# A change to a kernel

A Trainium2 kernel in raw Bass. Each change is traced through the code before it is run; then its result is given, and at the end why.

## The inputs

From the reference program:

~~~python
kernel_name = 'mk_sandwich_d1_jaxref_r4_ac2704'
_drawn_inputs = setup_inputs
def setup_inputs(seed: int=0):
    np.random.seed(seed)
    _w = jnp.asarray
    def _L0_attn_setup():
        import jax, jax.numpy as jnp
        import numpy as np
        DIM = 256
        HEADS = 16
        EPS = 1e-12
        key = jax.random.key(seed)
        ks = jax.random.split(key, 6)
        b, n, dim, h = (2, 512, DIM, HEADS)
        x = jax.random.normal(ks[0], (b, n, dim), dtype=jnp.float32)
        w_qkv = jax.random.normal(ks[1], (3 * dim, dim), dtype=jnp.float32) / np.sqrt(dim)
        w_out = jax.random.normal(ks[2], (dim, dim), dtype=jnp.float32) / np.sqrt(dim)
        b_out = jax.random.normal(ks[3], (dim,), dtype=jnp.float32) * 0.02
        norm_g = jnp.ones((1, h, 1, 1), dtype=jnp.float32)
        norm_b = jnp.zeros((1, h, 1, 1), dtype=jnp.float32)
        return {'x': x, 'w_qkv': w_qkv, 'w_out': w_out, 'b_out': b_out, 'norm_g': norm_g, 'norm_b': norm_b}
    _L0_attn_in = _L0_attn_setup()
    def _L0_ffn_setup():
        import jax, jax.numpy as jnp
        import numpy as np
        B, SEQ, DIM = (2, 1024, 256)
        E, S = (8, 128)
        HID = 4 * DIM
        SCALE = DIM ** 0.5
        def rmsnorm(x, gamma):
            n = jnp.linalg.norm(x, axis=-1, keepdims=True)
            return x / jnp.maximum(n, 1e-12) * SCALE * gamma
        key = jax.random.key(seed)
        ks = jax.random.split(key, 4)
        w_init = lambda k, shape: jax.random.normal(k, shape, dtype=jnp.float32) * 0.02
        return {'x': jax.random.normal(ks[0], (B, SEQ, DIM), dtype=jnp.float32), 'norm_gamma': jnp.ones((DIM,), jnp.float32), 'slot_norm_gamma': jnp.ones((DIM,), jnp.float32), 'slot_embeds': jax.random.normal(ks[1], (E, S, DIM), dtype=jnp.float32), 'w1': w_init(ks[2], (E, DIM, HID)), 'b1': jnp.zeros((E, HID), jnp.float32), 'w2': w_init(ks[3], (E, HID, DIM)), 'b2': jnp.zeros((E, DIM), jnp.float32)}
    _L0_ffn_in = _L0_ffn_setup()
    _d = {'L0_attn_x': _L0_attn_in['x'], 'L0_attn_w_qkv': _L0_attn_in['w_qkv'], 'L0_attn_w_out': _L0_attn_in['w_out'], 'L0_attn_b_out': _L0_attn_in['b_out'], 'L0_attn_norm_g': _L0_attn_in['norm_g'], 'L0_attn_norm_b': _L0_attn_in['norm_b'], 'L0_ffn_norm_gamma': _L0_ffn_in['norm_gamma'], 'L0_ffn_slot_norm_gamma': _L0_ffn_in['slot_norm_gamma'], 'L0_ffn_slot_embeds': _L0_ffn_in['slot_embeds'], 'L0_ffn_w1': _L0_ffn_in['w1'], 'L0_ffn_b1': _L0_ffn_in['b1'], 'L0_ffn_w2': _L0_ffn_in['w2'], 'L0_ffn_b2': _L0_ffn_in['b2']}
    _x0 = _d['L0_attn_x']
    _d['L0_attn_x'] = jax.random.normal(jax.random.fold_in(jax.random.key(seed), 1), (8, 512, 256), dtype=_x0.dtype)
    del _x0
    return _d
def setup_inputs(seed=0):
    import zlib
    import numpy as np
    out = dict(_drawn_inputs(seed))
    spreads = {'L0_attn_norm_g': (1.0, 0.2),
     'L0_attn_norm_b': (0.0, 0.1),
     'L0_ffn_norm_gamma': (1.0, 0.2),
     'L0_ffn_slot_norm_gamma': (1.0, 0.2),
     'L0_ffn_b1': (0.0, 0.1),
     'L0_ffn_b2': (0.0, 0.1)}
    factors = {'L0_attn_b_out': 4.533}
    for name, (base, spread) in spreads.items():
        noise = np.random.default_rng([zlib.crc32(name.encode()), seed]).standard_normal(out[name].shape)
        drawn = base * np.exp(spread * noise) if base else spread * noise
        out[name] = jnp.asarray(drawn.astype(out[name].dtype))
    for name, factor in factors.items():
        out[name] = (out[name] * factor).astype(out[name].dtype)
    return out
~~~

## The kernel

This version passes the check below. Parts that the changes do not touch are left out, as marked.

~~~python
from contextlib import ExitStack
import concourse.bass as bass
from concourse import mybir
from concourse.bass import ds
F32 = mybir.dt.float32
F32R = mybir.dt.float32r
ALU = mybir.AluOpType
ACT = mybir.ActivationFunctionType
AX = mybir.AxisListType
def attention_then_soft_moe(nc, x, wqkv_t, wout_t, bout, norm_g, norm_b, gamma, slot_gamma,
                            slots_in, w1, b1, w2, b2, identity, head_mask, head_pick, out):
    P = 128
    B, N, D = x.shape
    E, _, HID = w1.shape
    S = slots_in.shape[1]
    NT = N // P
    KD = D // P
    KH = HID // P
    HALVES = 2
    EH = E // HALVES
# ... lines 21 to 39 left out
    with ExitStack() as ctx:
# ... lines 41 to 46 left out
        ident = sb("ident", [P, P])
# ... lines 48 to 50 left out
        zero_col = sb("zero_col", [P, 1])
# ... lines 52 to 67 left out
        both = ctx.enter_context(ExitStack())
# ... lines 69 to 81 left out
        with ExitStack() as scope:
# ... lines 83 to 100 left out
            xn = sb("xn", [P, NT, D])
            xn_r = sb("xn_r", [P, 2, NT, D], F32R)
            xnT_r = sb("xnT_r", [P, 2, KD, N], F32R)
# ... lines 104 to 109 left out
            mask = sb("mask", [P, P])
# ... lines 111 to 120 left out
            heads = sb("heads", [P, KD, 2, P])
# ... lines 122 to 127 left out
        with ExitStack() as scope:
            sb = sb_in(scope)
            disp_r = [sb("disp_r0", [P, 2, NT, EH * S], F32R)]
            disp = sb("disp", [P, RING, N])
            y_r = sb("y_r", [P, 2, NT, D], F32R)
            disp_r.append(sb("disp_r1", [P, 2, NT, EH * S], F32R))
# ... lines 134 to 166 left out
        bank = [ctx.enter_context(nc.psum_tensor(f"bank{i}", [P, 512], F32)) for i in range(8)]
# ... lines 168 to 202 left out
        half_normed = sem("half_normed")
        half_hi = sem("half_hi")
        half_split = sem("half_split")
# ... lines 206 to 210 left out
        xn_ready = sem("xn_ready")
        xn_hi = sem("xn_hi")
        xn_split = sem("xn_split")
        xnT_in_psum = sem("xnT_in_psum")
        xnT_hi = sem("xnT_hi")
        xnT_split = sem("xnT_split")
        gram_in_psum = sem("gram_in_psum")
        gram_hi = sem("gram_hi")
        gram_split = sem("gram_split")
# ... lines 220 to 224 left out
        heads_ready = sem("heads_ready")
# ... lines 226 to 304 left out
        N_WARM = 11
        PAIRS = B // 2
        ROUND_AT = [4, 6, 10, 12]
        REST_AT = [5, 7, 12, 14]
        SUM_AT, MEAN_AT, CENTRE_AT = (3, 4), 5, (6, 8)
        BEGUN = 3
        OUT_ROW_AT = [(B - 3, 3), (B - 3, 5), (B - 2, 1), (B - 2, 3), (B - 2, 5), (B - 1, 1), (B - 1, 3), (B - 1, 5)]
        def attention_finished(eng):
            eng.wait_ge(proj_ready, B)
            eng.wait_ge(snT_ready, KD * HALVES)
        def last_front_finished(eng):
            eng.wait_ge(heads_in_psum, B)
# ... lines 317 to 322 stand in the diff
            return disp0[:, m % RING // 2, m % 2, :] if is_batch(b, 0) else disp[:, m % RING, :]
        def dispatch_cols(b, m):
            return [(neg_max0 if is_batch(b, 0) else neg_max)[:, m:m + 1],
                    (z_disp0 if is_batch(b, 0) else z_disp)[:, m:m + 1],
                    (rz_disp0 if is_batch(b, 0) else rz_disp)[:, m:m + 1]]
        def weights_finished(eng):
            eng.wait_ge(slots_ready, B * HALVES * KD)
            eng.wait_ge(comb_exp, B * E)
            for r in range(RING):
                eng.wait_ge(comb_stored[r], 16 * B * E // RING)
        def experts_finished(eng):
            eng.wait_ge(eo_steps, E * HALVES * KH)
# ... lines 335 to 346 left out
        def rest_of_eo(eng, b, u, h):
# ... lines 348 to 351 left out
            es = slice(h * EH, (h + 1) * EH)
            eng.tensor_tensor(eo_r[u][:, 1, es, 0:D], eo_rows(b)[:, es], eo_r[u][:, 0, es, 0:D].bitcast(F32),
                              ALU.subtract).then_inc(eor_split[h], 1)
# ... lines 355 to 358 left out
        def _(sp):
# ... lines 360 to 364 left out
            sp.dma_start(ident[:], identity).then_inc(ident_loaded, 16)
# ... lines 366 to 372 left out
            sp.dma_start(mask[:], head_mask).then_inc(consts_loaded, 16)
# ... lines 374 to 474 left out
        def _(pool):
            for k in range(KD):
                pool.wait_ge(wout_summed, k + 1)
                nc.gpsimd.tensor_scalar(woutT[:, k, :], woutT[:, k, :], w_mean[:, k:k + 1], None, ALU.subtract)\
                    .then_inc(wout_centred, 1)
            pool.wait_ge(bout_summed, 1)
            nc.gpsimd.tensor_scalar(bout_bc[:], bout_bc[:], b_mean[:], None, ALU.subtract).then_inc(bout_centred, 1)
            pool.wait_ge(se_step, 4)
            for h in range(HALVES):
                for n in range(h * EH, (h + 1) * EH):
                    last = nc.gpsimd.tensor_scalar(se[:, n, :], se[:, n, :], se_scale[:, n:n + 1], 1.0,
                                                   ALU.mult, ALU.mult)
                last.then_inc(se_normed, 1)
            def normalise_dispatch(b, m):
                pool.wait_ge(disp_inv, b * E + m + 1)
                alone(pool)
                nc.gpsimd.tensor_scalar(dispatch(b, m), dispatch(b, m), dispatch_cols(b, m)[2], 1.0,
                                        ALU.mult, ALU.mult).then_inc(disp_normed, 1)
            def rest_of_y(b, k):
# ... lines 494 to 496 left out
                nc.gpsimd.tensor_tensor(y_r[:, 1, :, cols], y_of(b)[:, :, cols], y_r[:, 0, :, cols].bitcast(F32),
                                        ALU.subtract).then_inc(y_split, 1)
            def centre_out_rows(j):
                pool.wait_ge(w2_summed, j + 1)
                nc.gpsimd.tensor_scalar(w2_raw[:, j, :], w2_raw[:, j, :], w2_mean[:, j:j + 1], None, ALU.subtract)\
                    .then_inc(w2_centred, 1)
            def weights_of(b, centre=False):
                for m in range(E):
                    if m in (4, 6):
                        rest_of_y(b, m // 2 - 2)
                    normalise_dispatch(b, m)
                    if centre and (b, m) in OUT_ROW_AT:
                        centre_out_rows(OUT_ROW_AT.index((b, m)))
            weights_of(0)
            with pool.Fori(1, B - 3) as b:
                weights_of(b)
            for b in range(B - 3, B):
                weights_of(b, centre=True)
        @block.tensor
# ... lines 516 to 538 stand in the diff
                        if first and m == 0 and n == len(steps) // 2:
                            pe.wait_ge(xn_split, 1)
                        last = pe.matmul(bank[2][:, m * D:(m + 1) * D], xn_r[:, i, t, m * P:(m + 1) * P],
                                         xn_r[:, j, t, :], start=(n == 0), stop=(n == len(steps) - 1))
                last.then_inc(gram_in_psum, 1)
            def gram_times_k(b):
                pe.wait_ge(gram_split, b + 1)
                pe.wait_ge(wqkv_split, 2)
                pe.wait_ge(qT_ready, b * KD + 1)
                steps = [(k, i, j) for k in range(KD) for i, j in PASSES]
                for m in range(KD):
                    for n, (k, i, j) in enumerate(steps):
                        last = pe.matmul(bank[0][:, m * D:(m + 1) * D], gram_r[:, i, k, m * P:(m + 1) * P],
                                         wqkv_r[:, j, k, D:2 * D], start=(n == 0), stop=(n == len(steps) - 1))
                last.then_inc(gk_in_psum, 1)
            def head_products(b):
                pe.wait_ge(gk_split, b + 1)
                steps = [(k, i, j) for k in range(KD) for i, j in PASSES]
# ... lines 557 to 563 stand in the diff
            def value_sums(b):
                for h in range(KD):
                    for k in range(KD):
                        last = pe.matmul(bank[3][:, h:h + 1],
                                         wqkvT[:, k, 2 * D + h * P:2 * D + (h + 1) * P], xsum[:, k:k + 1],
                                         start=(k == 0), stop=(k == KD - 1))
                last.then_inc(sums_in_psum, 1)
            def queries(b):
                pe.wait_ge(xnT_split, b + 1)
                pe.wait_ge(wqkv_split, 1)
                steps = [(k, i, j) for k in range(KD) for i, j in PASSES]
                for h in range(KD):
                    for n, (k, i, j) in enumerate(steps):
                        last = pe.matmul(bank[h][:, :], wqkv_r[:, i, k, h * P:(h + 1) * P], xnT_r[:, j, k, :],
                                         start=(n == 0), stop=(n == len(steps) - 1))
                    last.then_inc(qT_in_psum, 1)
            def gram_times_q(b, first, second):
                pe.wait_ge(heads_ready, b + 1)
                if not first:
                    pe.wait_ge(oT_split, b)
                    pe.wait_ge(snT_ready, KD if second else KD * HALVES)
                for h in range(KD):
                    last = pe.matmul(bank[4 + h][:, :], heads[:, h, 0, :], qT[:, h, :], start=True, stop=True)
                last.then_inc(gq_in_psum, 1)
            def outputs(b, first):
                if not first:
                    pe.wait_ge(proj_ready, b)
                for t in range(NT):
                    for h in range(KD):
                        at = (t % 2) * D + h * P
                        last = pe.matmul(bank[6 + t // 2][:, at:at + P], qT[:, h, t * P:(t + 1) * P],
                                         heads[:, h, 1, :], start=True, stop=True)
                last.then_inc(o_in_psum, 1)
            def norms(b):
                pe.wait_ge(qGq_ready, b + 1)
                for t in range(NT):
                    for h in range(KD):
                        at = (t * KD + h) * HPT
                        last = pe.matmul(bank[3][:, at:at + HPT], qGq[:, h, t * P:(t + 1) * P], head_sel[:],
                                         start=True, stop=True)
                last.then_inc(norm_in_psum, 1)
            def transpose_o(b):
                pe.wait_ge(o_scaled, b + 1)
                for h in range(KD):
                    for t in range(NT):
                        last = pe.transpose(bank[4 + h][:, t * P:(t + 1) * P], o_tok[:, t, h * P:(h + 1) * P], ident[:])
# ... lines 610 to 620 left out
            def transpose_slots(h):
                pe.wait_ge(se_normed, h + 1)
                pe.wait_ge(oT_split, h + 1)
                for k in range(KD):
                    for e in range(EH):
                        last = pe.transpose(bank[4 + k][:, e * S:(e + 1) * S],
                                            se[:, h * EH + e, k * P:(k + 1) * P], ident[:])
                    last.then_inc(seT_in_psum, 1)
            def attention(b, front=True, back=True, first_back=False, second_back=False, before_y=False):
                if front:
                    transpose_xn(b, not back)
                    gram_of_x(b, not back)
                if back:
                    gram_times_q(b - 1, first_back, second_back)
                    outputs(b - 1, first_back)
                    norms(b - 1)
                if front:
                    queries(b)
                if front:
                    gram_times_k(b)
                if back:
# ... lines 642 to 647 stand in the diff
                if back:
                    projection(b - 1)
            pe.wait_ge(se_step, 1)
            for _ in range(N_WARM):
                pe.matmul(bank[7][:, 0:P], ones_f[:], ones_f[:], start=True, stop=True)
            pe.wait_ge(ident_loaded, 16)
            attention(0, back=False)
            pe.wait_ge(consts_loaded, 16 * N_CONSTS)
            attention(1, first_back=True)
            transpose_slots(0)
            attention(2, second_back=True)
            transpose_slots(1)
            with pe.Fori(3, B - 1) as b:
                attention(b)
            def transpose_y(b, u, first=False, to=6):
# ... lines 663 to 667 left out
                for k in range(KD):
# ... lines 669 to 672 left out
                    for t in range(NT):
                        last = pe.transpose(bank[to + k][:, t * P:(t + 1) * P], y[:, u, t, k * P:(k + 1) * P], ident[:])
# ... lines 675 to 685 left out
            def transpose_dispatch(b, m, first=False):
# ... lines 687 to 689 left out
                for t in range(NT):
                    last = pe.transpose(bank[2 + m % 2][:, t * S:(t + 1) * S], dispatch(b, m)[:, t * P:(t + 1) * P],
                                        ident[:])
                last.then_inc(dispT_in_psum, 1)
            fill_steps = [(t, i, j) for t in range(NT) for i, j in PASSES]
            def fill_slots(b, h, k, part, first=False):
                if part == 0:
                    pe.wait_ge(disp_split, b * E + (h + 1) * EH)
# ... lines 698 to 707 left out
            def transpose_min(b, last=False):
# ... lines 709 to 711 left out
                for t in range(NT):
                    done = pe.transpose(bank[6][:, t * P:(t + 1) * P], run_min[:, t * P:(t + 1) * P], ident[:])
# ... lines 714 to 830 left out
            def combine(b, u, last=False):
# ... lines 832 to 836 left out
                for m, t in order:
                    if t == 0 and m % EH == 0:
                        pe.wait_ge(eor_split[m // EH], b + 1)
# ... lines 840 to 861 left out
        def _(sc):
            act_fn = nc.scalar.activation
            def square_slots(begin, end):
                sc.wait_ge(se_loaded, 16)
                for e in range(begin, end):
                    if e:
                        sc.wait_ge(se_squared, e)
                    act_fn(se_sq[:], se[:, e, :], ACT.Square, bias=zero_col[:], accum_out=se_sum[:, e:e + 1])\
                        .then_inc(se_squared, 1)
            def root_slots():
                sc.wait_ge(se_squared, E)
                act_fn(se_scale[:], se_sum[:], ACT.Sqrt, bias=zero_col[:]).then_inc(se_rooted, 1)
            def round_slots(h):
                for k in range(KD):
                    sc.wait_ge(seT_in_psum, h * KD + k + 1)
                    act_fn(snT[:, 0, k, h * EH * S:(h + 1) * EH * S], bank[4 + k][:, :], ACT.Copy,
                           scale=both_gam[:, k:k + 1]).then_inc(snT_hi, 1)
            def root_first():
                half = NT // 2
                sc.wait_ge(half_aggr, 1)
                act_fn(rstd[:, 0:half], mv[:, 0:half, 1], ACT.Sqrt, bias=eps_ln[:]).then_inc(half_std, 1)
                sc.wait_ge(x_aggr, 1)
                act_fn(rstd[:, half:NT], mv[:, half:NT, 1], ACT.Sqrt, bias=eps_ln[:]).then_inc(x_std, 1)
            def round_first():
                half = NT // 2
                sc.wait_ge(half_normed, 1)
                act_fn(xn_r[:, 0, 0:half], xn[:, 0:half], ACT.Copy).then_inc(half_hi, 1)
                sc.wait_ge(xn_ready, 1)
                act_fn(xn_r[:, 0, half:NT], xn[:, half:NT], ACT.Copy).then_inc(xn_hi, 1)
            def root_x(b):
                sc.wait_ge(x_aggr, b + 1)
                act_fn(rstd[:], mv[:, :, 1], ACT.Sqrt, bias=eps_ln[:]).then_inc(x_std, 1)
            def round_xn(b):
# ... lines 895 to 907 stand in the diff
                if not first:
                    sc.wait_ge(gk_in_psum, b)
                act_fn(gram_r[:, 0], bank[2][:, :].rearrange("p (k d) -> p k d", k=KD), ACT.Copy)\
                    .then_inc(gram_hi, 1)
            def round_gk(b, first):
                if not first:
                    sc.wait_ge(heads_in_psum, b)
                sc.wait_ge(gk_in_psum, b + 1)
                act_fn(gk_r[:, 0], bank[0][:, :].rearrange("p (k d) -> p k d", k=KD), ACT.Copy).then_inc(gk_hi, 1)
            def keep_qT(b, h, first):
                if not first:
                    sc.wait_ge(o_in_psum, b)
                    sc.wait_ge(qGq_ready, b)
                sc.wait_ge(qT_in_psum, b * KD + h + 1)
                act_fn(qT[:, h, :], bank[h][:, :], ACT.Copy).then_inc(qT_ready, 1)
            def root_norm(b):
                sc.wait_ge(norm_clamped, b + 1)
                act_fn(nrm[:], nrm[:], ACT.Sqrt, bias=zero_col[:]).then_inc(norm_rooted, 1)
            def round_oT(b, first):
                if not first:
                    sc.wait_ge(proj_in_psum, b)
                for h in range(KD):
                    sc.wait_ge(oT_in_psum, b * KD + h + 1)
                    alone(sc)
                    act_fn(oT_r[:, 0, h, :], bank[4 + h][:, :], ACT.Identity, bias=vb[:, ds(b % 2, 1), h:h + 1]
                           .rearrange("p a c -> p (a c)")).then_inc(oT_hi, 1)
            def square_proj(b, first=False, begin=0, end=NT):
# ... lines 935 to 938 left out
                for t in range(begin, end):
                    if t:
                        sc.wait_ge(p_squared, b * NT + t)
                    act_fn(squares[:], proj[:, t, :], ACT.Square, bias=zero_col[:], accum_out=proj_sq[:, t:t + 1])\
                        .then_inc(p_squared, 1)
            def root_proj(b, first=False):
# ... lines 945 to 947 left out
                act_fn(rstd2[:], proj_sq[:], ACT.Sqrt, bias=eps_ln[:], scale=1.0 / D).then_inc(p_std, 1)
            def square_x2(b, begin, end):
                for t in range(begin, end):
# ... lines 951 to 958 left out
                    act_fn(squares[:], proj[:, t, :], ACT.Square, scale=-1.0,
                           bias=mv_x[:, ds(at, 1), 0:1].rearrange("p a c -> p (a c)"),
                           accum_out=x2_sq[:, ds(at, 1)]).then_inc(x2_squared, 1)
            def mean_out_weights():
                sc.wait_ge(wout_loaded, 16)
                for k in range(KD):
                    act_fn(w_row[:, k, :], woutT[:, k, :], ACT.Copy, scale=1.0 / D, accum_out=w_mean[:, k:k + 1])\
                        .then_inc(wout_summed, 1)
            def mean_out_bias():
                sc.wait_ge(consts_loaded, 16 * N_CONSTS)
                act_fn(w_row[:, KD, :], bout_bc[:], ACT.Copy, scale=1.0 / D, accum_out=b_mean[:])\
                    .then_inc(bout_summed, 1)
            def attention(b, front=True, following=True, back=True, end=True, first_back=False, first_end=False,
                          before_y=False):
                if before_y:
                    root_x2(0, B // 2)
                if front:
                    round_xnT(b, not back)
                if front and not back:
                    sc.wait_ge(wkv_loaded, 16)
                    act_fn(wqkv_r[:, 0, :, D:3 * D], wqkvT[:, :, D:3 * D], ACT.Copy).then_inc(wqkv_hi, 1)
                if end:
# ... lines 981 to 993 stand in the diff
                    root_norm(b - 1)
                if end and back:
                    square_x2(b - 2, 2, 3)
                if front:
                    keep_qT(b, 0, not back)
                if end and back:
                    square_x2(b - 2, 3, 4)
                if front:
                    keep_qT(b, 1, not back)
                if front and not back:
                    root_x(1)
# ... lines 1005 to 1013 stand in the diff
                    round_yT(0, first=True, at=0)
                if first_back:
                    sc.wait_ge(wout_centred, KD)
                    act_fn(wout_r[:, 0], woutT[:], ACT.Copy).then_inc(wout_hi, 1)
                if following and back:
                    round_xn(b + 1)
            def round_yT(b, first=False, at=6):
                for k in range(KD):
                    sc.wait_ge(yT_in_psum, b * KD + k + 1)
                    if k == 0 and not first:
                        sc.wait_ge(logits_in_psum, b * E)
                    act_fn(yT_r[:, 0, k, :], bank[at + k][:, :], ACT.Copy).then_inc(yT_hi, 1)
            def root_x2(begin, end):
                sc.wait_ge(x2_squared, end * NT)
                cols = slice(begin * NT, end * NT)
                act_fn(roots[:, 0, cols], x2_sq[:, cols], ACT.Sqrt, bias=eps_ln[:], scale=1.0 / D)
                act_fn(roots[:, 1, cols], x2_sq[:, cols], ACT.Sqrt, bias=zero_col[:], scale=1.0 / D)\
                    .then_inc(y_rooted, 1)
            sc.wait_ge(consts_set, 1)
            act_fn(warm[:], zero_col[:], ACT.Sqrt, bias=zero_col[:])
# ... lines 1034 to 1036 left out
            act_fn(wqkv_r[:, 0, :, 0:D], wqkvT[:, :, 0:D], ACT.Copy).then_inc(wqkv_hi, 1)
            attention(0, back=False, end=False)
            attention(1, end=False, first_back=True)
# ... lines 1040 to 1045 left out
            def round_y(b, k, first=False):
# ... lines 1047 to 1053 left out
                act_fn(y_r[:, 0, :, cols], y_of(b)[:, :, cols], ACT.Copy).then_inc(y_hi, 1)
            def exp_dispatch(b, m, first):
# ... lines 1056 to 1059 left out
                act_fn(dispatch(b, m), neg_logits(b, m), ACT.Exp, bias=least, scale=-1.0,
                       accum_out=total).then_inc(disp_exp, 1)
            def round_dispatch(b, m, first):
                sc.wait_ge(dispT_in_psum, b * E + m + 1)
                h = m // EH
                if m % EH == 0 and not first:
# ... lines 1066 to 1068 left out
                elif m == EH:
                    attention_finished(sc)
                act_fn(disp_r[h][:, 0, :, (m % EH) * S:(m % EH + 1) * S],
                       bank[2 + m % 2][:, :].rearrange("p (t s) -> p t s", t=NT), ACT.Copy).then_inc(disp_hi, 1)
            def keep_slots(b, h, k):
                sc.wait_ge(slots_in_psum, (b * HALVES + h) * KD + k + 1)
                alone(sc)
                dst = slots_eo[:, h * EH * HALVES:(h + 1) * EH * HALVES, :].rearrange("p (e f) n -> p e (f n)", f=HALVES)
                at = b * S + b // BH * (KD * HALF - BH * S) + k * HALF
                act_fn(dst[:, :, ds(at, S)], bank[4 + k][:, :].rearrange("p (e s) -> p e s", e=EH), ACT.Copy,
                       scale=gam[:, k:k + 1]).then_inc(slots_ready, 1)
            def exp_combine(b, m):
                sc.wait_ge(comb_shifted, b * E + m + 1)
                act_fn(comb[:, m % RING, :], comb[:, m % RING, :], ACT.Exp, bias=zero_col[:], scale=-1.0)\
                    .then_inc(comb_exp, 1)
            def sum_out_rows(j):
# ... lines 1085 to 1088 left out
                act_fn(w2_row[:], w2_raw[:, j, :], ACT.Copy, scale=1.0 / D, accum_out=w2_mean[:, j:j + 1])\
# ... lines 1090 to 1111 left out
            def weights_of(b, second=False, last=False):
                for m in range(E):
                    if is_batch(b, 2) and m % 2:
                        square_proj(B - 1, begin=m // 2, end=m // 2 + 1)
                    if is_batch(b, 4) and m < NT:
                        square_x2(B - 1, m, m + 1)
                    if is_batch(b, b) and (b, m) in OUT_ROW_AT:
# ... lines 1119 to 1128 left out
                    if is_batch(b, 3) and m == 0:
                        root_proj(B - 1)
                    if is_batch(b, 5) and m == 0:
# ... lines 1132 to 1141 left out
            def round_weights(e, q, n, c):
# ... lines 1143 to 1146 left out
                act_fn(hi, raw, ACT.Copy).then_inc(w_hi[n], 1)
# ... lines 1148 to 1165 left out
            def activate(e, i, first):
# ... lines 1167 to 1173 left out
                act_fn(act[:, i % 2, :], bank[i % RING][:, :], ACT.Gelu, bias=b1_sb[:, ds(e * KH + i % KH, 1)])\
# ... lines 1175 to 1178 left out
                act_fn(act_r[:, i % RING, 0, :], act[:, i % 2, :], ACT.Copy).then_inc(h_hi, 1)
            def round_combine(b, u, m, first=False):
# ... lines 1181 to 1184 left out
                act_fn(comb_r[:, m % RING, 0, :], comb_in[u][:, m, :], ACT.Copy).then_inc(comb_hi, 1)
            def round_eo(b, u, h):
# ... lines 1187 to 1189 left out
                es = slice(h * EH, (h + 1) * EH)
                act_fn(eo_r[u][:, 0, es, 0:D], eo_rows(b)[:, es], ACT.Copy).then_inc(eor_hi, 1)
# ... lines 1192 to 1216 left out
            def square_mix(b, u, t):
                sc.wait_ge(comb_used, (b + 1) * E)
                act_fn(squared[:, t, :], bank[4 * u + t][:, 0:DZ], ACT.Square, bias=zero_col[:],
                       accum_out=mix_sq[:, u, t:t + 1]).then_inc(mix_squared, 1)
            def root_mix(b, u):
# ... lines 1222 to 1224 left out
                act_fn(rstd_d[:, u, :], mix_sq[:, u, :], ACT.Sqrt, bias=zero_col[:], scale=1.0 / D)                    .then_inc(mix_rooted, 1)
# ... lines 1226 to 1248 left out
            for t in range(NT):
                sc.wait_ge(end_mixed, t + 1)
                act_fn(squared[:, t, :], bank[4 + t][:, 0:DZ], ACT.Square, bias=zero_col[:],
                       accum_out=mix_sq[:, 1, t:t + 1]).then_inc(end_squared, 1)
                sc.wait_ge(end_squared, t + 1)
                act_fn(rstd_d[:, 1, t:t + 1], mix_sq[:, 1, t:t + 1], ACT.Sqrt, bias=zero_col[:], scale=1.0 / D)\
                    .then_inc(end_rooted, 1)
        @block.vector
        def _(dve):
            v = nc.vector
            v.memset(eps_ln[:], LN_EPS)
            v.memset(zero_col[:], 0.0)
# ... lines 1261 to 1268 left out
            v.tensor_tensor(pad_r[:, 1], pad[:], pad_r[:, 0].bitcast(F32), ALU.subtract).then_inc(pad_set, 1)
            def scale_slots():
                dve.wait_ge(consts_loaded, 16 * N_CONSTS)
                v.tensor_tensor(both_gam[:], gam[:], sgam[:], ALU.mult).then_inc(se_step, 1)
                dve.wait_ge(se_rooted, 1)
                v.tensor_scalar(se_scale[:], se_scale[:], NORM_EPS, 1.0 / ROOT_D, ALU.max, ALU.mult)\
# ... lines 1275 to 1277 left out
            def rest_of_slots(h):
                for k in range(KD):
                    dve.wait_ge(snT_hi, h * KD + k + 1)
                    cols = slice(h * EH * S, (h + 1) * EH * S)
                    v.scalar_tensor_tensor(out=snT[:, 1, k, cols], in0=bank[4 + k][:, :],
                                           scalar=both_gam[:, k:k + 1], in1=snT[:, 0, k, cols].bitcast(F32),
                                           op0=ALU.mult, op1=ALU.subtract).then_inc(snT_ready, 1)
            def rest_of_wqkv(part):
                cols = slice(D, 3 * D) if part else slice(0, D)
                dve.wait_ge(wqkv_hi, part + 1)
                v.tensor_tensor(wqkv_r[:, 1, :, cols], wqkvT[:, :, cols], wqkv_r[:, 0, :, cols].bitcast(F32),
                                ALU.subtract).then_inc(wqkv_split, 1)
            def norm_first():
                half = NT // 2
                first, second = range(half), range(half, NT)
# ... lines 1293 to 1309 left out
                v.reciprocal(rstd[:, 0:half], rstd[:, 0:half]).then_inc(half_step, 1)
                dve.wait_ge(half_step, 2)
                dve.wait_ge(half_aggr, 1)
                for t in first:
                    last = v.tensor_scalar(xn[:, t, :], xin[:, t, :], mv[:, t, 0:1], rstd[:, t:t + 1],
                                           ALU.subtract, ALU.mult)
                last.then_inc(half_normed, 1)
                dve.wait_ge(x_std, 1)
                v.reciprocal(rstd[:, half:NT], rstd[:, half:NT]).then_inc(x_rstd, 1)
                dve.wait_ge(x_rstd, 1)
                for t in second:
                    last = v.tensor_scalar(xn[:, t, :], xin[:, t, :], mv[:, t, 0:1], rstd[:, t:t + 1],
                                           ALU.subtract, ALU.mult)
                last.then_inc(xn_ready, 1)
                v.tensor_copy(mv_x[:, 0:NT, :], mv[:]).then_inc(x_mean_kept, 1)
                dve.wait_ge(half_hi, 1)
                v.tensor_tensor(xn_r[:, 1, 0:half], xn[:, 0:half], xn_r[:, 0, 0:half].bitcast(F32), ALU.subtract)\
                    .then_inc(half_split, 1)
                dve.wait_ge(xn_hi, 1)
                v.tensor_tensor(xn_r[:, 1, half:NT], xn[:, half:NT], xn_r[:, 0, half:NT].bitcast(F32), ALU.subtract)\
                    .then_inc(xn_split, 1)
# ... lines 1331 to 1336 left out
                alone(dve)
                for t in range(NT):
                    last = v.bn_aggr(mv[:, t, :], st[:, t, :])
                last.then_inc(x_aggr, 1)
            def invert_x_std(b):
                dve.wait_ge(x_std, b + 1)
                v.reciprocal(rstd[:], rstd[:]).then_inc(x_rstd, 1)
            def norm_x(b, begin=0, end=NT):
                if begin == 0:
                    dve.wait_ge(x_rstd, b + 1)
                    dve.wait_ge(xnT_in_psum, b * KD)
                    dve.wait_ge(xn_split, b)
# ... lines 1349 to 1364 stand in the diff
                dve.wait_ge(gram_hi, b + 1)
# ... lines 1366 to 1377 stand in the diff
                                ALU.mult).then_inc(heads_ready, 1)
            def rest_of_gk(b):
                dve.wait_ge(gk_hi, b + 1)
                v.tensor_tensor(gk_r[:, 1], bank[0][:, :].rearrange("p (k d) -> p k d", k=KD),
                                gk_r[:, 0].bitcast(F32), ALU.subtract).then_inc(gk_split, 1)
            def times_q(b):
                dve.wait_ge(gq_in_psum, b + 1)
                for h in range(KD):
                    last = v.tensor_tensor(qGq[:, h, :], bank[4 + h][:, :], qT[:, h, :], ALU.mult)
                last.then_inc(qGq_ready, 1)
            def clamp_norm(b):
                dve.wait_ge(norm_in_psum, b + 1)
                v.tensor_scalar(nrm[:], bank[3][:, 0:NT * KD * HPT], NORM_EPS * NORM_EPS, None, ALU.max)\
                    .then_inc(norm_clamped, 1)
            def scale_o(b):
# ... lines 1393 to 1396 left out
                for c in range(2):
                    last = v.tensor_tensor(
# ... lines 1399 to 1401 left out
                        ALU.mult)
                last.then_inc(o_scaled, 1)
            def rest_of_oT(b):
                for h in range(KD):
                    dve.wait_ge(oT_hi, b * KD + h + 1)
                    alone(dve)
                    last = v.scalar_tensor_tensor(out=oT_r[:, 1, h, :], in0=bank[4 + h][:, :],
                                                  scalar=vb[:, ds(b % 2, 1), h:h + 1].rearrange("p a c -> p (a c)"),
                                                  in1=oT_r[:, 0, h, :].bitcast(F32),
                                                  op0=ALU.add, op1=ALU.subtract)
# ... lines 1412 to 1424 left out
            def add_proj(b, begin=0, end=NT):
# ... lines 1426 to 1430 left out
                for t in range(begin, end):
                    v.scalar_tensor_tensor(out=proj[:, t, :], in0=proj[:, t, :], scalar=rstd2[:, t:t + 1],
                                           in1=x_rows(b, t, 1).rearrange("p a d -> p (a d)"),
                                           op0=ALU.mult, op1=ALU.add).then_inc(x2_ready, 1)
            def rest_of_out_weights():
                dve.wait_ge(wout_hi, 1)
                v.tensor_tensor(wout_r[:, 1], woutT[:], wout_r[:, 0].bitcast(F32), ALU.subtract)\
                    .then_inc(wout_split, 1)
            def attention(b, front=True, following=True, back=True, end=True, first_back=False, first_end=False,
                          before_y=False):
                if end:
# ... lines 1442 to 1444 left out
                if front and not back:
# ... lines 1446 to 1451 left out
                if back:
                    times_q(b - 1)
                if front and back:
                    rest_of_gram(b)
                if end:
                    add_proj(b - 2)
                if back:
                    clamp_norm(b - 1)
                    scale_o(b - 1)
                if first_back:
                    scale_slots()
                if following:
                    invert_x_std(b + 1)
                    norm_x(b + 1, 0, NT if back else NT // 2)
                if before_y:
                    make_y(0, False)
                if front:
                    rest_of_gk(b)
                if front and not back:
                    norm_x(1, NT // 2, NT)
                if back:
                    rest_of_oT(b - 1)
# ... lines 1474 to 1480 stand in the diff
                if before_y:
                    for k in range(KD):
                        rest_of_yT(0, k, at=0)
                if following and back:
                    rest_of_xn(b + 1)
            def scale_y(n, begin, end):
                cols = slice(begin * NT, end * NT)
                inv_dev, length = sc_parts[:, 0, cols], sc_parts[:, 1, cols]
                dve.wait_ge(y_rooted, n + 1)
                v.reciprocal(inv_dev, roots[:, 0, cols]).then_inc(y_step, 1)
                dve.wait_ge(y_step, 4 * n + 1)
                v.scalar_tensor_tensor(out=length, in0=roots[:, 1, cols], scalar=ROOT_D, in1=inv_dev,
                                       op0=ALU.mult, op1=ALU.mult).then_inc(y_step, 1)
                dve.wait_ge(y_step, 4 * n + 2)
                v.tensor_scalar(length, length, NORM_EPS, 1.0 / ROOT_D, ALU.max, ALU.mult).then_inc(y_step, 1)
# ... lines 1496 to 1498 left out
                v.tensor_tensor(sc_y[:, cols], length, inv_dev, ALU.mult).then_inc(y_scaled, 1)
            def make_y(b, free=True):
# ... lines 1501 to 1504 left out
                for t in range(NT):
                    at = b * NT + t
                    last = v.tensor_scalar(y_of(b)[:, t, :], x2[:, t, :], mv_x[:, ds(at, 1), 0:1].rearrange(
                        "p a c -> p (a c)"), sc_y[:, ds(at, 1)], ALU.subtract, ALU.mult)
                last.then_inc(y_ready, 1)
            def rest_of_yT(b, k, at=6):
                dve.wait_ge(yT_hi, b * KD + k + 1)
                v.tensor_tensor(yT_r[:, 1, k, :], bank[at + k][:, :], yT_r[:, 0, k, :].bitcast(F32),
                                ALU.subtract).then_inc(yT_ready, 1)
            norm_first()
            rest_of_wqkv(0)
            attention(0, back=False, end=False)
            attention(1, end=False, first_back=True)
# ... lines 1518 to 1524 left out
            def keep_logits(b, m, first):
# ... lines 1526 to 1530 left out
                v.tensor_scalar(neg_logits(b, m), bank[m % 2][:, :], -1.0, None, ALU.mult, ALU.min,
# ... lines 1532 to 1543 left out
            def shift_combine(b, m, first=False):
# ... lines 1545 to 1548 left out
                v.tensor_tensor(comb[:, m % RING, :], neg_logits(b, m), bank[7][:, :], ALU.subtract)\
# ... lines 1550 to 1554 left out
            def rest_of_dispatch(b, m):
                dve.wait_ge(disp_hi, b * E + m + 1)
                h, cols = m // EH, slice((m % EH) * S, (m % EH + 1) * S)
                v.tensor_tensor(disp_r[h][:, 1, :, cols], bank[2 + m % 2][:, :].rearrange("p (t s) -> p t s", t=NT),
                                disp_r[h][:, 0, :, cols].bitcast(F32), ALU.subtract).then_inc(disp_split, 1)
            def shift_of_tokens(b, first):
# ... lines 1561 to 1566 left out
                for t in range(NT):
                    v.tensor_scalar(diag[:, t, :], ident[:], tok_min[:, t:t + 1], None, ALU.mult)\
# ... lines 1569 to 1608 left out
            def weights_of(b, second=False, last=False):
# ... lines 1610 to 1613 left out
                for m in range(E):
# ... lines 1615 to 1626 left out
                    if is_batch(b, 3) and m >= NT:
                        add_proj(B - 1, m - NT, m - NT + 1)
                    if is_batch(b, 5) and m == 4:
# ... lines 1630 to 1645 left out
            def rest_of_weights(e, q, n, c):
                raw, hi, lo = weight_half(q, n, c)
                dve.wait_ge(w_hi[n], 2 * e + c + 1)
                v.tensor_tensor(lo, raw, hi.bitcast(F32), ALU.subtract).then_inc(w_split[n], 1)
# ... lines 1650 to 1655 left out
            def rest_of_slots(e, f):
                dve.wait_ge(sl_hi, e * HALVES + f + 1)
                v.tensor_tensor(sl_r[f][:, 1], slots_of(e, f), sl_r[f][:, 0].bitcast(F32), ALU.subtract)\
# ... lines 1659 to 1682 left out
            def rest_of_act(e, i):
                n = e * HALVES * KH + i
                dve.wait_ge(h_hi, n + 1)
                v.tensor_tensor(act_r[:, i % RING, 1, :], act[:, i % 2, :], act_r[:, i % RING, 0, :].bitcast(F32),
                                ALU.subtract).then_inc(h_split, 1)
# ... lines 1688 to 1700 left out
            def rest_of_combine(b, u, m):
                dve.wait_ge(comb_hi, b * E + m + 1)
                v.tensor_tensor(comb_r[:, m % RING, 1, :], comb_in[u][:, m, :], comb_r[:, m % RING, 0, :].bitcast(F32),
                                ALU.subtract).then_inc(comb_split, 1)
# ... lines 1705 to 1708 left out
            def mean_of_rows(e):
                dve.wait_ge(w2_summed, 3 * e + KH - 1)
                v.tensor_scalar(w2_mean[:], w2_mean[:], 1.0 / D, None, ALU.mult).then_inc(w2_summed, 1)
            def centre_rows(e, c):
                dve.wait_ge(w2_summed, 3 * e + KH)
                cols = slice(c * KH // 2, (c + 1) * KH // 2)
                v.tensor_tensor(w2_raw[:, cols, :], w2_raw[:, cols, :], w2_mean[:, cols].unsqueeze(2)
                                .to_broadcast([P, KH // 2, D]), ALU.subtract).then_inc(w2_centred, 1)
            def centre_bias(c, step):
                es = slice(c * EH, (c + 1) * EH)
# ... lines 1719 to 1721 left out
                else:
                    dve.wait_ge(b2_summed, 3)
                    v.tensor_tensor(b2_bc[:, es], b2_bc[:, es], b2_mean[:, es].unsqueeze(2).to_broadcast([P, EH, D]),
                                    ALU.subtract).then_inc(b2_centred, 1)
            def centre(e, i, first):
# ... lines 1727 to 1735 left out
                if i == MEAN_AT:
                    mean_of_rows(e)
                    if first:
                        dve.wait_ge(b2_summed, 2)
                        v.tensor_scalar(b2_mean[:], b2_mean[:], 1.0 / D, None, ALU.mult).then_inc(b2_summed, 1)
# ... lines 1741 to 1774 left out
            def mix_with_x2(b, u):
# ... lines 1776 to 1782 left out
                for t in range(NT):
                    last = v.scalar_tensor_tensor(out=mix[:, u, t, :], in0=bank[4 * u + t][:, 0:D],
                                                  scalar=rstd_d[:, u, t:t + 1], in1=x2_d[:, u, t, :],
                                                  op0=ALU.mult, op1=ALU.add)
# ... lines 1787 to 1804 left out
            for t in range(NT):
# ... lines 1806 to 1808 left out
                v.scalar_tensor_tensor(out=mix[:, 1, t, :], in0=bank[4 + t][:, 0:D], scalar=rstd_d[:, 1, t:t + 1],
                                       in1=x2_d[:, 1, t, :], op0=ALU.mult, op1=ALU.add).then_inc(end_ready, 1)
def kernel(L0_attn_x, L0_attn_w_qkv, L0_attn_w_out, L0_attn_b_out, L0_attn_norm_g, L0_attn_norm_b,
# ... lines 1812 to 1816 left out
    P = 128
    x = np.asarray(L0_attn_x)
    D = x.shape[2]
    heads = np.asarray(L0_attn_norm_g).size
    per_head = D // heads
# ... lines 1822 to 1849 left out
~~~

## The check

Each version is built for the chip and then run in the instruction-level simulator with its race detector on. The run must end, and the outputs must be finite and agree with the reference within bounds. A version can fail by a data race, a semaphore race, a deadlock, NaN or inf, wrong values, a read of memory that it has not written, or a refusal by the build. The simulator fills memory that was never written with NaN and refuses most reads of bytes that still belong to an earlier tile.

## Change 1, to the kernel above

~~~diff
--- before.py
+++ after.py
@@ -317,6 +317,10 @@
             eng.wait_ge(xn_split, B)
         def is_batch(b, n):
             return isinstance(b, int) and b == n
+        def xnT_bank(b, k):
+            return bank[6 + k] if is_batch(b, 1) else bank[k]
+        def heads_bank(b):
+            return bank[4] if is_batch(b, 0) else bank[2]
         def neg_logits(b, m):
             return neg_lt0[:, m // 2, m % 2, :] if is_batch(b, 0) else neg_lt[:, m, :]
         def dispatch(b, m):
@@ -516,23 +520,29 @@
         def _(pe):
             def transpose_xn(b, first):
                 if first:
-                    pe.wait_ge(half_normed, 1)
-                    for k in range(KD):
-                        for t in range(NT // 2):
-                            pe.transpose(bank[k][:, t * P:(t + 1) * P], xn[:, t, k * P:(k + 1) * P], ident[:])
+                    half_of_xn(0)
                 pe.wait_ge(xn_ready, b + 1)
-                if not first:
+                if not first and not is_batch(b, 1):
                     pe.wait_ge(gk_split, b)
                 for k in range(KD):
-                    for t in range(NT // 2 if first else 0, NT):
-                        last = pe.transpose(bank[k][:, t * P:(t + 1) * P], xn[:, t, k * P:(k + 1) * P], ident[:])
+                    for t in range(NT // 2 if first or is_batch(b, 1) else 0, NT):
+                        last = pe.transpose(xnT_bank(b, k)[:, t * P:(t + 1) * P], xn[:, t, k * P:(k + 1) * P], ident[:])
                     last.then_inc(xnT_in_psum, 1)
+            def half_of_xn(b):
+                pe.wait_ge(half_normed, b + 1)
+                for k in range(KD):
+                    for t in range(NT // 2):
+                        pe.transpose(xnT_bank(b, k)[:, t * P:(t + 1) * P], xn[:, t, k * P:(k + 1) * P], ident[:])
             def gram_of_x(b, first):
                 if first:
                     pe.wait_ge(half_split, 1)
                 else:
                     pe.wait_ge(xn_split, b + 1)
-                    pe.wait_ge(heads_ready, b)
+                    if is_batch(b, 1):
+                        pe.wait_ge(half_split, 2)
+                        pe.wait_ge(gram_split, 1)
+                    else:
+                        pe.wait_ge(heads_ready, b)
                 steps = [(t, i, j) for t in range(NT) for i, j in PASSES]
                 for m in range(KD):
                     for n, (t, i, j) in enumerate(steps):
@@ -557,7 +567,7 @@
                 for h in range(KD):
                     for n, (k, i, j) in enumerate(steps):
                         both = wqkv_r[:, j, k, D:3 * D].rearrange("p (a c) -> p a c", a=2)[:, :, h * P:(h + 1) * P]
-                        last = pe.matmul(bank[2][:, h * D:(h + 1) * D].rearrange("p (a c) -> p a c", a=2),
+                        last = pe.matmul(heads_bank(b)[:, h * D:(h + 1) * D].rearrange("p (a c) -> p a c", a=2),
                                          gk_r[:, i, k, h * P:(h + 1) * P], both,
                                          start=(n == 0), stop=(n == len(steps) - 1))
                 last.then_inc(heads_in_psum, 1)
@@ -642,6 +652,8 @@
                     transpose_o(b - 1)
                 if front:
                     value_sums(b)
+                    if not back:
+                        half_of_xn(1)
                     head_products(b)
                 if before_y:
                     transpose_y(0, 0, first=True, to=0)
@@ -895,13 +907,20 @@
                 sc.wait_ge(xn_ready, b + 1)
                 sc.wait_ge(gram_in_psum, b)
                 act_fn(xn_r[:, 0], xn[:], ACT.Copy).then_inc(xn_hi, 1)
+            def round_second():
+                half = NT // 2
+                sc.wait_ge(half_normed, 2)
+                sc.wait_ge(gram_in_psum, 1)
+                act_fn(xn_r[:, 0, 0:half], xn[:, 0:half], ACT.Copy).then_inc(half_hi, 1)
+                sc.wait_ge(xn_ready, 2)
+                act_fn(xn_r[:, 0, half:NT], xn[:, half:NT], ACT.Copy).then_inc(xn_hi, 1)
             def round_xnT(b, first):
                 if not first:
                     sc.wait_ge(qT_in_psum, b * KD)
                     sc.wait_ge(sums_in_psum, b)
                 for k in range(KD):
                     sc.wait_ge(xnT_in_psum, b * KD + k + 1)
-                    act_fn(xnT_r[:, 0, k, :], bank[k][:, :], ACT.Identity, bias=zero_col[:],
+                    act_fn(xnT_r[:, 0, k, :], xnT_bank(b, k)[:, :], ACT.Identity, bias=zero_col[:],
                            accum_out=xsum[:, k:k + 1]).then_inc(xnT_hi, 1)
             def round_gram(b, first):
                 sc.wait_ge(gram_in_psum, b + 1)
@@ -981,13 +1000,16 @@
                     square_proj(b - 2, first_end)
                     root_proj(b - 2, first_end)
                 if first_back:
-                    square_slots(EH, E)
-                    root_slots()
-                    mean_out_bias()
+                    mean_out_weights()
+                    square_slots(0, EH)
                 if front:
                     round_gram(b, not back)
                 if following and back:
                     root_x(b + 1)
+                if first_back:
+                    square_slots(EH, E)
+                    root_slots()
+                    mean_out_bias()
                 if end and back:
                     square_x2(b - 2, 0, 2)
                 if back:
@@ -1005,9 +1027,7 @@
                 if front:
                     round_gk(b, not back)
                 if front and not back:
-                    round_xn(1)
-                    mean_out_weights()
-                    square_slots(0, EH)
+                    round_second()
                 if back:
                     round_oT(b - 1, first_back)
                 if before_y:
@@ -1349,16 +1369,26 @@
                 for t in range(begin, end):
                     last = v.tensor_scalar(xn[:, t:t + 1, :], x_rows(b, t, 1), mv[:, t, 0:1], rstd[:, t:t + 1],
                                            ALU.subtract, ALU.mult)
-                if end == NT:
+                if end < NT:
+                    last.then_inc(half_normed, 1)
+                else:
                     last.then_inc(xn_ready, 1)
                     v.tensor_copy(mv_x[:, ds(b * NT, NT), :], mv[:]).then_inc(x_mean_kept, 1)
+            def rest_of_second():
+                half = NT // 2
+                dve.wait_ge(half_hi, 2)
+                v.tensor_tensor(xn_r[:, 1, 0:half], xn[:, 0:half], xn_r[:, 0, 0:half].bitcast(F32), ALU.subtract)\
+                    .then_inc(half_split, 1)
+                dve.wait_ge(xn_hi, 2)
+                v.tensor_tensor(xn_r[:, 1, half:NT], xn[:, half:NT], xn_r[:, 0, half:NT].bitcast(F32), ALU.subtract)\
+                    .then_inc(xn_split, 1)
             def rest_of_xn(b):
                 dve.wait_ge(xn_hi, b + 1)
                 v.tensor_tensor(xn_r[:, 1], xn[:], xn_r[:, 0].bitcast(F32), ALU.subtract).then_inc(xn_split, 1)
             def rest_of_xnT(b):
                 for k in range(KD):
                     dve.wait_ge(xnT_hi, b * KD + k + 1)
-                    last = v.tensor_tensor(xnT_r[:, 1, k, :], bank[k][:, :], xnT_r[:, 0, k, :].bitcast(F32),
+                    last = v.tensor_tensor(xnT_r[:, 1, k, :], xnT_bank(b, k)[:, :], xnT_r[:, 0, k, :].bitcast(F32),
                                            ALU.subtract)
                 last.then_inc(xnT_split, 1)
             def rest_of_gram(b):
@@ -1366,12 +1396,13 @@
                 v.tensor_tensor(gram_r[:, 1], bank[2][:, :].rearrange("p (k d) -> p k d", k=KD),
                                 gram_r[:, 0].bitcast(F32), ALU.subtract).then_inc(gram_split, 1)
             def keep_heads(b, first):
+                heads_psum = heads_bank(b)
                 dve.wait_ge(heads_in_psum, b + 1)
                 if not first:
                     dve.wait_ge(o_in_psum, b)
                 for h in range(KD):
-                    v.tensor_tensor(heads[:, h, 0, :], bank[2][:, h * D:h * D + P], mask[:], ALU.mult)
-                    v.scalar_tensor_tensor(out=heads[:, h, 1, :], in0=bank[2][:, h * D + P:(h + 1) * D],
+                    v.tensor_tensor(heads[:, h, 0, :], heads_psum[:, h * D:h * D + P], mask[:], ALU.mult)
+                    v.scalar_tensor_tensor(out=heads[:, h, 1, :], in0=heads_psum[:, h * D + P:(h + 1) * D],
                                            scalar=g_col[:, h:h + 1], in1=mask[:], op0=ALU.mult, op1=ALU.mult)
                 dve.wait_ge(sums_in_psum, b + 1)
                 v.tensor_tensor(vb[:, ds(b % 2, 1), :].rearrange("p a c -> p (a c)"), bank[3][:, 0:KD], b_col[:],
@@ -1474,7 +1505,7 @@
                 if first_back:
                     rest_of_out_weights()
                 if front and not back:
-                    rest_of_xn(1)
+                    rest_of_second()
                     dve.wait_ge(consts_loaded, 16 * N_CONSTS)
                 if front:
                     keep_heads(b, not back)
~~~

### Trace

1. The hunks, in order.
- New `xnT_bank(b, k)`: banks 6 and 7 for batch 1, else 0 and 1. New `heads_bank(b)`: bank 4 for batch 0, else bank 2.
- PE `transpose_xn` and `half_of_xn`: semaphores `half_normed`, `xn_ready`, `gk_split`, `xnT_in_psum`; the `gk_split` wait goes for batch 1.
- PE `gram_of_x`: batch 1 waits `half_split` 2 and `gram_split` 1 instead of `heads_ready`.
- PE `head_products`: writes `heads_bank(b)`.
- PE `attention(0)`: `half_of_xn(1)` between `value_sums(0)` and `head_products(0)`.
- ACT: `round_second` replaces `round_xn(1)`; `round_xnT` reads `xnT_bank`; `mean_out_weights` and both `square_slots` calls move within `attention(1)`.
- DVE: `norm_x` increments `half_normed` on a partial range; `rest_of_second` is added; `rest_of_xnT` and `keep_heads` use the new banks.

2. Helpers. In a `Fori`, `b` is not a Python int, so `is_batch` is False and banks 0, 1 and 2 are used as before. Batches 0 to 2 pass ints. Both helpers are defined in the outer scope before the engine blocks, and every engine picks the same bank for the same batch.

3. Semaphore counts. `half_normed` gets 1 from `norm_first` and 2 from `norm_x(1, 0, NT // 2)`. Later calls use `end=NT`, giving `xn_ready`. `norm_x(1, NT // 2, NT)` gives `xn_ready` 2. `half_hi`, `half_split`, `xn_hi` and `xn_split` each reach 2 in `round_second` and `rest_of_second`. These match the waits in `gram_of_x(1)`.

4. Does the early `half_of_xn(1)` deadlock? PE waits `half_normed` 2. DVE reaches it after `invert_x_std(1)`, which needs `x_std` 2 from ACT `root_x(1)`. ACT issues that after both `keep_qT(0, h)`, fed by `queries(0)`, earlier on PE. `rest_of_gk(0)` comes after the first half norm on DVE, and its input `gk_in_psum` precedes `half_of_xn(1)` on PE. No cycle forms.

5. Is `xn_r` overwritten too early? `round_second` waits `gram_in_psum` 1, the last reader in batch 0. `rest_of_second` follows `half_hi` 2 and `xn_hi` 2, both behind that wait. `xn` itself is rewritten by `norm_x(2)` only after `xnT_in_psum` 4 and `xn_split` 2, which cover both transpose halves and the residual reads. Closed.

6. Bank 2 in `gram_of_x(1)`. The batch 0 gram was read by `round_gram(0)` and then by the DVE instruction that increments `gram_split` to 1, itself behind `gram_hi` 1. Batch 0 heads sit in bank 4, so bank 2 is free. In batch 2 the code waits `heads_ready` 2, after `keep_heads(1)` has read bank 2. Closed by those waits.

7. Bank 4. `head_products(0)` writes it, `keep_heads(0)` reads it, and `gram_times_q(0)` overwrites it after `pe.wait_ge(heads_ready, b + 1)` = 1. No earlier user of bank 4 is printed. That move is ordered.

8. Banks 0 and 1 for `queries(1)`. Bank 0 last held gk of batch 0; `head_products(0)` waited `gk_split` 1, which follows both readers. Bank 1 last held the queries read by `keep_qT(0, 1)`, ahead of `round_gk(0)` on ACT and therefore behind that same chain. Ordered.

9. Moved ACT work. `square_slots(0, EH)` runs before `square_slots(EH, E)`, so the `se_squared` waits rise in order. `mean_out_weights` precedes ACT's `wout_centred` wait at the end of `attention(1)`, so Pool can supply it. `root_slots` precedes DVE's need of `se_rooted` without waiting on it. No cycle.

10. Banks 6 and 7 in batch 1. The transposed x of batch 1 is complete there at `xnT_in_psum` 4. Its readers are `act_fn(xnT_r[:, 0, k, :], xnT_bank(b, k)[:, :], ...)` on ACT and `v.tensor_tensor(xnT_r[:, 1, k, :], xnT_bank(b, k)[:, :], ...)` on DVE, ending in `xnT_split` 2. Who writes the banks next? PE in `attention(1, first_back=True)` runs `transpose_xn(1)`, `gram_of_x(1)`, `gram_times_q(0, True, ...)`, `outputs(0, True)`, `norms(0)`, `queries(1)`. `outputs` contains `bank[6 + t // 2][:, at:at + P]`: t = 0, 1 write bank 6; t = 2, 3 write bank 7.

11. Does a wait put those writes after the reads? `outputs` has `if not first: pe.wait_ge(proj_ready, b)`, and `first` is True, so it waits on nothing. The earlier PE waits after `attention(0)` are `consts_loaded`, `xn_ready` 2, `xn_split` 2, `half_split` 2, `gram_split` 1 and `heads_ready` 1.

12. Could one of these imply the reads transitively? `heads_ready` 1 comes from `keep_heads(0)`, in DVE's `attention(0)`. `xn_split` 2 comes from `rest_of_second()`, also in `attention(0)`, and its ACT source `xn_hi` 2 ends ACT's `attention(0)`. `round_xnT(1)` is issued afterwards, in ACT's `attention(1)`, and `rest_of_xnT(1)` must follow it through `xnT_hi` 3 and 4. No increment from either call is awaited before `outputs(0)`. The first such wait is `pe.wait_ge(xnT_split, b + 1)` in `queries(1)`, after the writes.

13. Could the long gram and gq matmuls hide it? They may separate them in time, but that is not an ordering: ACT may still be on `mean_out_weights`-free `round_xnT(1)` while DVE lags behind its own queue. The Trainium skill's PSUM page says engines run independently against a bank and the hardware does not arbitrate: a TensorE write meeting a VectorE or ScalarE read in one bank and quadrant is a collision. Before the change these transposes lay in banks 0 and 1, apart from `outputs`.

14. Correction to step 13: `mean_out_weights` follows `round_xnT(1)` on ACT, so it does not delay that read; the missing edge is unaffected.

15. Weighing. Counts, deadlock, banks 0 to 4 and `xn` buffers all close. The unordered pair of `outputs(0)` against `round_xnT(1)` and `rest_of_xnT(1)` on banks 6 and 7 exists in the semaphore graph on every schedule. The race detector is expected to report it before any value is compared.

Verdict before the run: it fails with a data race (chance of passing: 6 in 100).

### Result

The version failed with a data race.

~~~text
PsumBankConflict: PSUM bank conflict (core 0): PE WRITE(bank6) and the earlier Activation READ(bank6) both use PSUM bank 6, partitions 0-31, and nothing orders them: the earlier instruction is Activation instruction #17 and engine PE is only synchronized with Activation instructions through #16.
Prior Instruction I-4855 : ACT Activation wait:S[xnT_in_psum]>=3 out=[dt.float32r@xnT_r_set:[[2048, 128], [1, 512]], dt.float32@xsum_set:[[2, 128], [1, 1]]] in=[dt.float32@bank6_set:[[512, 128], [1, 512]], dt.float32@zero_col_set:[[1, 128], [1, 1]], 1, 0] func=ActivationFunctionType.Identity  update:S[xnT_hi]++1
Current Instruction I-855 :  PE Matmult out=[dt.float32@bank6_set:[[512, 128], [1, 128]]] in=[dt.float32@heads_set+128:[[512, 128], [1, 128]], dt.float32@qT_set:[[1024, 128], [1, 128]]] start_tensor_calc=True stop_tensor_calc=True tile_size=(128, 128) tile_position=(0, 0) 
~~~

## Trying a fix

Steps 10 to 12 found this. I-855 is `outputs(0, True)` writing `bank6`; I-4855, Activation #17, is `round_xnT(1)` reading it after `xnT_in_psum` 3, beyond PE's #16. `outputs` needs `xnT_split` 2, which follows ACT's and DVE's reads of both banks.

~~~diff
--- before.py
+++ after.py
@@ -597,4 +597,6 @@
                 last.then_inc(gq_in_psum, 1)
             def outputs(b, first):
+                if first:
+                    pe.wait_ge(xnT_split, b + 2)
                 if not first:
                     pe.wait_ge(proj_ready, b)
~~~

`rest_of_xnT(1)` waits for both `xnT_hi` increments, so `xnT_split` 2 orders all reads of banks 6 and 7. The new wait could deadlock only if that call followed DVE work needing `outputs(0)`; it likely stands in the left-out lines before `times_q(0)`. The count matches the later wait in `queries(1)`. The moved `root_x(2)`, now before `root_slots`, is the other risk: its `x_aggr` source is not fully printed. Chance of passing: 86 in 100.

The patched version passed the check.

The pass confirms that the wait orders the conflicting accesses and does not deadlock; the patched version was not run on a chip. The patch cures the fault and gives up any start of `outputs(0)` before the batch 1 split. The forecast's "moved `root_x(2)`" is false: `root_x(b + 1)` stayed in place, and `root_slots` moved below it. The place of `rest_of_xnT(1)` was guessed from left-out lines.

## Why change 1 failed

The deciding rule, stated by the message and by the Trainium skill's PSUM page, is that two engines on one bank and quadrant need ordering. In the kernel before the change the data lay in banks 0 and 1, whose next PE writer, `queries(1)`, waits for the split. On a chip an overlap raises `PSUM_COLLISION`, and an early write would destroy unread data; how often they would overlap is not run.

The trace in hindsight. The verdict was right, and steps 10 to 12 decided it. Step 1 is false: "`mean_out_weights` and both `square_slots` calls move within `attention(1)`". `mean_out_weights()` and `square_slots(0, EH)` came from `if front and not back`, that is from `attention(0)`; of those calls, `square_slots(EH, E)` alone moved within `attention(1)`. The failing run settles the ACT read of bank 6 against PE. The same hazard for bank 7 and for the DVE reads follows from the code, but no run reported it, since the run stopped at the first conflict. The pass of the patched version supports the closings of steps 4 to 9 in the simulator. The place of `rest_of_xnT(1)` in DVE's `attention` is in left-out lines; step 12 needed just its `xnT_hi` waits.

To carry over. When data moves to another PSUM bank, find the uses of that bank before and after it, including first-trip calls that skip their wait, and check that waits, directly or through other engines, order every two accesses by different engines in one quadrant.
